# A change to a kernel

A Trainium2 kernel in raw Bass. Each change is traced through the code before it is run; then its result is given, and at the end why.

## The inputs

From the reference program:

~~~python
kernel_name = 'mk_metaformer_d1_conv_nhwc256_r4_9af472'
~~~

The reference program's inputs, by name, type and shape:

~~~text
x: float32 [2, 32, 32, 64]
L0_conv_W_prep: float32 [64, 1280]
L0_conv_b_prep: float32 [1280]
L0_conv_intrinsic: float32 [8, 15, 15, 65]
L0_conv_W_fin: float32 [256, 64]
L0_conv_b_fin: float32 [64]
L0_ffn_Wr: float32 [64, 8]
L0_ffn_br: float32 [8]
L0_ffn_ln_g: float32 [8, 64]
L0_ffn_ln_b: float32 [8, 64]
L0_ffn_W1: float32 [8, 64, 256]
L0_ffn_b1: float32 [8, 256]
L0_ffn_W2: float32 [8, 256, 64]
L0_ffn_b2: float32 [8, 64]
~~~

## The kernel

This version passes the check below. Parts that the changes do not touch are left out, as marked.

~~~python
from contextlib import ExitStack
import concourse.bass as bass
from concourse import mybir
F32 = mybir.dt.float32
F32R = mybir.dt.float32r
I32 = mybir.dt.int32
BF16 = mybir.dt.bfloat16
ALU = mybir.AluOpType
ACT = mybir.ActivationFunctionType
AX = mybir.AxisListType
P = 128
C = 64
NH, HD = 8, 32
WH = 8
WT = WH * WH
NW = 32
NPAIR = NW // 2
NG = NPAIR // 4
TOK = NW * WT
SIDE = 2 * WH - 1
NREL = SIDE * SIDE
NE, HID = 8, 256
EPS_C, EPS_T, EPS_S = 1e-6, 1e-5, 1e-5
QN, Q, K_, KM, V = range(5)
LAG = 16
KINDS = [QN, QN, KM, KM, Q, Q]
def make_plan():
    plan = [(("b1",), 3, 1)] + [(("xt", j), (0, 1, 2, 7)[j], 1) for j in range(NG)]
    def prep(c, n):
        return [(("bd", c, n), 4 + n, 1 if c else 2)]
# ... lines 31 to 89 left out
def metaformer_kernel(nc, x, W_prep, b_prep, rel, rel0, W_fin, b_fin, Wr, br, ln_g, ln_b, W1, b1,
                      W2, b2, out):
    before, at_fill, at_drain = {}, {}, {}
# ... lines 93 to 100 left out
        before[use] = (bank, open_part.pop(bank, drains[bank]))
# ... lines 102 to 104 left out
    with ExitStack() as ctx:
        sem = lambda name: ctx.enter_context(nc.semaphore(name))
        bank_filled = [sem(f"bank{b}_filled") for b in range(8)]
        bank_drained = [sem(f"bank{b}_drained") for b in range(8)]
        PS = [ctx.enter_context(nc.psum_tensor(f"PS{b}", [P, 512], F32)) for b in range(8)]
        def filled(*use):
            return bank_filled[at_fill[use][0]], at_fill[use][1]
        def drained(*use):
            return bank_drained[at_drain[use][0]], at_drain[use][1]
        base = 16640
        arena = ctx.enter_context(nc.sbuf_tensor("arena", [P, (229344 - base - 512) // 4], F32))
        cursor = [base]
        def sb(name, shape, dt=F32, at=None):
            size = 2 if dt == BF16 else 4
            for n in shape[1:]:
                size *= n
            size = -(-size // 32) * 32
            where = at if at is not None else cursor
            t = nc.alloc_sbuf_tensor_at(name, shape, dt, offset=where[0])
            where[0] += size
            return t
        XR = sb("XR", [P, NPAIR, C])
        W2s = sb("W2s", [P, 16, C])
        KT = sb("KT", [P, 2, TOK])
        XC = sb("XC", [P, TOK], F32R)
        WVH = sb("WVH", [P, 256], F32R)
        WVL = sb("WVL", [P, 256], F32R)
        WF = sb("WF", [P, 2, C])
        IDN = sb("IDN", [P, P])
        IDB = sb("IDB", [P, P], BF16)
        ONES2 = sb("ONES2", [P, 32])
        SEL = sb("SEL", [24, 4, P], BF16)
        TRI = sb("TRI", [P, NE, NE], BF16)
        BP = sb("BP", [P, 10])
# ... lines 139 to 141 left out
        LNG = sb("LNG", [P, NE])
        BRB = sb("BRB", [P, NE])
        WRs = sb("WRs", [P, NE])
        WRR = sb("WRR", [P, 2, NE], F32R)
        MV = sb("MV", [P, NPAIR, 2])
        RZ = sb("RZ", [P, 3, NG, 4])
        NHALF = sb("NHALF", [P, 32])
        BNS = sb("BNS", [P, 4, 6])
        tn_at = [cursor[0]]
        TN = sb("TN", [P, NPAIR, 4, 2, WT])
        tm_at = [cursor[0]]
        TM = sb("TM", [P, P, WT])
        bd_at = [[cursor[0]], [cursor[0] + 32768]]
        BD = [sb(f"BD{n}", [P, 2, 4, 1024]) for n in range(2)]
        region = cursor[0]
        XN = sb("XN", [P, NPAIR, 2, C], at=tm_at)
        CEN = sb("CEN", [P, P], at=tm_at)
        LNB = sb("LNB", [C, NE], at=tm_at)
        BFB = sb("BFB", [P, C], at=tm_at)
        RB = sb("RB", [NH, NREL], at=tm_at)
        EB = sb("EB", [NH, WH, SIDE, WH], at=tm_at)
        RS = sb("RS", [P, NPAIR], at=tm_at)
        VE = sb("VE", [P, NPAIR], at=tm_at)
        RA = sb("RA", [P, NPAIR], at=tm_at)
        NB = sb("NB", [P, NPAIR], at=tm_at)
        WS = sb("WS", [P, 1280], at=tm_at)
        REL = sb("REL", [P, 2, 2, NREL], at=tm_at)
        PN = sb("PN", [P, 2, WH, SIDE, WH], at=tm_at)
        W1E = sb("W1E", [C, NE * HID], at=tn_at)
        r_at = [region]
        WHI = sb("WHI", [P, 1024], F32R, at=r_at)
        WLO = sb("WLO", [P, 1024], F32R, at=r_at)
        XS = sb("XS", [P, NW, WT], F32R, at=r_at)
        ab_at = [r_at[0]]
        PM = sb("PM", [P, 2, WH, SIDE, WH], at=r_at)
        BI = sb("BI", [P, 4, WT], at=r_at)
        STG = [sb(f"STG{n}", [P, 2, 1024], at=r_at) for n in range(2)]
        late = [region]
        OR = sb("OR", [P, 8, 4, 2, HD + 1], at=late)
        ON = sb("ON", [P, 4, 2, 4, HD], at=late)
        ONT = sb("ONT", [P, 4, 2, P], at=late)
        VA = sb("VA", [P, 4, 4, 2], at=late)
        VB = sb("VB", [P, 4, 4, 2], at=late)
        RSC = sb("RSC", [P, 4, 4, 2], at=late)
        PX = sb("PX", [P, 4, NE], at=late)
        M1 = sb("M1", [P, 4], at=late)
        WARM = sb("WARM", [P, 1], at=tm_at)
        AR = sb("AR", [P, 4, NE], at=late)
        G3 = sb("G3", [P, 4, 3, NE], BF16, at=late)
        ab_at[0] = max(ab_at[0], late[0])
        SR = [sb(f"SR{n}", [P, 512], at=ab_at) for n in range(3)]
        SQ = [sb(f"SQ{n}", [P, 512], at=ab_at) for n in range(2)]
        BV = [sb(f"BV{n}", [P, NH, 2, HD + 1], at=ab_at) for n in range(3)]
        rest = [ab_at[0]]
        SSB = sb("SSB", [P, 512], at=rest)
        LG = sb("LG", [P, 4, NE], at=rest)
        PR = sb("PR", [P, 4, NE], at=rest)
        Z = sb("Z", [P, 4, C], at=rest)
        Z2 = sb("Z2", [P, 4, 2, C], at=rest)
        CG = sb("CG", [P, 4, NE, NE], at=rest)
        CE = sb("CE", [P, 4, NE, NE], BF16, at=rest)
        assert rest[0] <= 229344, rest
        W1H = sb("W1H", [P, NE * HID], F32R, at=bd_at[0])
        W1L = sb("W1L", [P, NE * HID], F32R, at=bd_at[0])
        X2 = sb("X2", [P, TOK], F32R, at=bd_at[0])
        W1R = sb("W1R", [P, 4, HID], at=bd_at[0])
        GT = sb("GT", [24, TOK], BF16, at=bd_at[0])
        HR = [sb(f"HR{n}", [P, 512], at=bd_at[1]) for n in range(4)]
        GB = [sb(f"GB{n}", [P, 512], at=bd_at[1]) for n in range(2)]
        AC = [sb(f"AC{n}", [P, 512], at=bd_at[1]) for n in range(2)]
        GM = sb("GM", [P, 512], at=bd_at[1])
        scratch = nc.dram_tensor("bias_rows", [NH, WH, SIDE * WH], F32).ap()
        x_in = [sem(f"x_in{j}") for j in range(NG)]
        wprep_in = sem("wprep_in")
        w1e_in = sem("w1e_in")
        lnb_in = sem("lnb_in")
        b1_in = sem("b1_in")
        rel_in = sem("rel_in")
        rel0_in = sem("rel0_in")
        small_in = sem("small_in")
        bias_out = sem("bias_out")
        bias_in = sem("bias_in")
        w1r_in = sem("w1r_in")
        result_out = sem("result_out")
        dve_step = sem("dve_step")
        act_step = sem("act_step")
        pool_step = sem("pool_step")
        consts_ready = sem("consts_ready")
        bd_zeroed = sem("bd_zeroed")
        bv_zeroed = sem("bv_zeroed")
        pm_ready = sem("pm_ready")
        pn_ready = sem("pn_ready")
        bias_rows = sem("bias_rows_ready")
        whi_ready = sem("whi_ready")
        wlo_ready = sem("wlo_ready")
        mv_ready = sem("mv_ready")
        rsc_ready = sem("rsc_ready")
        rz_ready = sem("rz_ready")
        wvh_ready = sem("wvh_ready")
        wvl_ready = sem("wvl_ready")
        xchi_ready = sem("xchi_ready")
        bd_in = [sem(f"bd_in{n}") for n in range(2)]
        half_zeroed = sem("half_zeroed")
        half_spread = sem("half_spread")
        rx_ready = sem("rx_ready")
        xn_ready = sem("xn_ready")
        xn2_ready = sem("xn2_ready")
        xhi_ready = sem("xhi_ready")
        sq_ready = sem("sq_ready")
        on_ready = sem("on_ready")
        wrh_ready = sem("wrh_ready")
        wrr_ready = sem("wrr_ready")
        z2_ready = sem("z2_ready")
        x2hi_ready = sem("x2hi_ready")
        arg_ready = sem("arg_ready")
        tanh_ready = sem("tanh_ready")
        g3_ready = sem("g3_ready")
        w1h_ready = sem("w1h_ready")
        w1l_ready = sem("w1l_ready")
        down_done = sem("down_done")
        gate_done = sem("gate_done")
        sq_used = sem("sq_used")
        xb_ready = sem("xb_ready")
        def moved(c):
            return bd_in[c % 2], 4 * 16 * ((c + 1) // 2)
        block = ctx.enter_context(nc.Block())
        @block.sync
        def _(sp):
            for j in range(NG):
                sp.dma_start(XR[:, 4 * j:4 * j + 4, :], x[:, 4 * j:4 * j + 4, :]).then_inc(x_in[j], 16)
            sp.dma_start(W1E[:, :].rearrange("p (e h) -> p e h", e=NE), W1).then_inc(w1e_in, 16)
            sp.dma_start(WS[0:C, :], W_prep).then_inc(wprep_in, 16)
            sp.dma_start(WS[C:P, :], W_prep).then_inc(wprep_in, 16)
            sp.dma_start(B1[:, :], b1).then_inc(b1_in, 16)
            sp.dma_start(REL[:, :, :, :], rel).then_inc(rel_in, 16)
            for dst, src in ((BP[:, :], b_prep),
                             (B2[:, :], b2), (LNG[0:C, :], ln_g), (LNG[C:P, :], ln_g),
                             (BFB[:, :], b_fin.partition_broadcast(P)),
                             (BRB[:, :], br.partition_broadcast(P)), (WRs[0:C, :], Wr), (WRs[C:P, :], Wr),
                             (WF[:, :, :], W_fin), (W2s[:, :, :], W2)):
                sp.dma_start(dst, src).then_inc(small_in, 16)
            for c in range(1, 6):
                for n in range(4):
                    sp.wait_ge(*drained("bd", c, n))
                if c == 1:
                    sp.wait_ge(bd_zeroed, 2)
                else:
                    sp.wait_ge(*filled("t", 8 * (c - 2) + 7))
                for h in range(4):
                    r = slice(HD * h, HD * h + HD)
                    sp.dma_start(BD[c % 2][r, :, h, :], STG[c % 2][r, :, :]).then_inc(bd_in[c % 2], 16)
                if c == 1:
                    sp.wait_ge(bias_rows, 1)
                    sp.dma_start(scratch, EB[:, :, :, :].rearrange("h j r c -> h j (r c)")).then_inc(bias_out, 16)
                    sp.wait_ge(bias_out, 16)
                    for g in range(2):
                        for oy in range(WH):
                            lo = (WH - 1 - oy) * WH
                            src = scratch[4 * g:4 * g + 4, :, lo:lo + WT].rearrange("h j i -> j h i")
                            r0 = g * C + oy * WH
                            sp.dma_start(BI[r0:r0 + WH, :, :], src).then_inc(bias_in, 16)
            sp.wait_ge(*filled("score", NPAIR // 2 - 1))
            for half in range(2):
                if half:
                    sp.wait_ge(w1l_ready, 4)
                for d in range(2):
                    sp.dma_start(W1R[d * C:d * C + C, :, :], W1[:, 4 * half:4 * half + 4, :]).then_inc(w1r_in, 16)
            for j in range(NG):
                sp.wait_ge(*drained("out", j))
                sp.dma_start(out[:, 4 * j:4 * j + 4, :], XR[:, 4 * j:4 * j + 4, :]).then_inc(result_out, 16)
            sp.wait_ge(result_out, 16 * NG)
        N_SMALL = 10
        NDVE = 3
        @block.gpsimd
        def _(pool):
            n = [0]
            def step(ins):
                n[0] += 1
                ins.then_inc(pool_step, 1)
                pool.wait_ge(pool_step, n[0])
            pool.dma_start(LNB[:, :], ln_b).then_inc(lnb_in, 16)
            pool.dma_start(RB[:, :], rel0).then_inc(rel0_in, 16)
            step(pool.memset(IDN[:, :], 0.0))
            pool.affine_select(out=IDN[:, :], in_=IDN[:, :], compare_op=ALU.not_equal, fill=1.0, base=0,
                               pattern=[[-1, P]], channel_multiplier=1).then_inc(consts_ready, 1)
            step(pool.memset(NHALF[:, :], -0.5))
            step(pool.memset(BD[0][:, 0, 2:4, :], 0.0))
            step(pool.memset(BD[0][:, 1, 0:2, :], 0.0))
            pool.memset(BD[0][:, 1, 2:4, :], 0.0).then_inc(bd_zeroed, 1)
            pool.wait_ge(bd_zeroed, 1)
            pool.wait_ge(whi_ready, 1)
            nc.gpsimd.tensor_tensor(WLO[:, :], WS[:, 0:V * 256], WHI[:, :].bitcast(F32),
                                    ALU.subtract).then_inc(wlo_ready, 1)
            pool.wait_ge(wlo_ready, 1)
            pool.memset(BD[1][:, :, :, :], 0.0).then_inc(bd_zeroed, 1)
            step(pool.memset(CEN[:, :], 0.0))
            step(pool.memset(CEN[0:C, 0:C], -1.0 / WT))
            step(pool.memset(CEN[C:P, C:P], -1.0 / WT))
            pool.wait_ge(consts_ready, 1)
            pool.tensor_tensor(CEN[:, :], CEN[:, :], IDN[:, :], ALU.add).then_inc(consts_ready, 1)
            pool.wait_ge(rel_in, 16)
            for ij in range(WH):
                src = REL[:, 1, :, :].rearrange("p g (r c) -> p g r c", c=SIDE)
                pool.tensor_copy(PM[:, :, ij, :, :], src[:, :, :, WH - 1 - ij:2 * WH - 1 - ij]).then_inc(pm_ready, 1)
            pool.wait_ge(small_in, 16 * N_SMALL)
            pool.wait_ge(xn_ready, NDVE)
            pool.wait_ge(xn2_ready, NG - NDVE)
            nc.gpsimd.tensor_tensor(XR[:, :, :], XR[:, :, :], BFB[:, :].unsqueeze(1).to_broadcast([P, NPAIR, C]),
                                    ALU.add).then_inc(xb_ready, 1)
            pool.wait_ge(xb_ready, 1)
            step(pool.memset(ONES2[:, :], 0.0))
            step(pool.memset(ONES2[0:C, 0:1], 1.0))
            step(pool.memset(ONES2[C:P, 1:2], 1.0))
            step(pool.memset(SEL[:, :, :], 0.0))
            sel = SEL[:, :, :].rearrange("k p (d c) -> k p d c", d=2)
            for part in range(3):
                step(pool.affine_select(out=sel, in_=sel, compare_op=ALU.not_equal, fill=1.0, base=-NE * part,
                                        pattern=[[-2, 4], [-1, 2], [0, C]], channel_multiplier=1))
            step(pool.memset(TRI[:, :, :], 1.0))
            step(pool.affine_select(out=TRI[:, :, :], in_=TRI[:, :, :], compare_op=ALU.is_gt, fill=0.0, base=0,
                                    pattern=[[1, NE], [-1, NE]], channel_multiplier=0))
            pool.tensor_copy(IDB[:, :], IDN[:, :]).then_inc(consts_ready, 1)
            pool.wait_ge(*filled("t", 31))
            pool.wait_ge(*moved(4))
            for m, v in enumerate(BV):
                if m == 2:
                    pool.wait_ge(*moved(5))
                step(pool.memset(v[:, :, :, :], 0.0))
                step(pool.memset(v[0:C, :, 0, HD:HD + 1], 1.0))
                pool.memset(v[C:P, :, 1, HD:HD + 1], 1.0).then_inc(bv_zeroed, 1)
                pool.wait_ge(bv_zeroed, m + 1)
            G = nc.gpsimd
            for t in range(NPAIR + 12):
                j, r = divmod(t - 6, 4)
                if r == 0 and 0 <= j < NG:
                    pool.wait_ge(*drained("st", j))
                    vb = VB[:, :, :, :].rearrange("p q h g -> p (q h g)")
                    step(G.tensor_scalar(vb, vb, 0.0, 1.0 / (WT - 1), ALU.max, ALU.mult))
                    step(G.tensor_scalar(vb, vb, EPS_S, None, ALU.add))
                    if j >= 1:
                        pool.wait_ge(on_ready, 4 * j)
                    G.tensor_tensor(RSC[:, :, :, :].rearrange("p q h g -> p (q h g)"), vb, NHALF[:, :],
                                    ALU.pow).then_inc(rsc_ready, 1)
                j, r = divmod(t - 12, 4)
                if r == 0 and 0 <= j < NG:
                    pool.wait_ge(mv_ready, j + 1)
                    pool.wait_ge(rsc_ready, min(j + 2, NG))
                    v, r1, r2 = MV[:, 4 * j:4 * j + 4, 1], RZ[:, 0, j, :], RZ[:, 1, j, :]
                    work = RZ[:, 2, j, :]
                    step(G.tensor_scalar(work, v, EPS_T, None, ALU.add))
                    G.tensor_tensor(r1, work, NHALF[:, 0:4], ALU.pow).then_inc(rz_ready, 1)
                    pool.wait_ge(rz_ready, 3 * j + 1)
                    step(G.tensor_tensor(work, r1, r1, ALU.mult))
                    step(G.tensor_tensor(work, work, v, ALU.mult))
                    step(G.tensor_scalar(work, work, EPS_T, None, ALU.add))
                    G.tensor_tensor(r2, work, NHALF[:, 0:4], ALU.pow).then_inc(rz_ready, 1)
                    pool.wait_ge(rz_ready, 3 * j + 2)
                    G.tensor_tensor(work, work, r2, ALU.mult).then_inc(rz_ready, 1)
                    pool.wait_ge(rz_ready, 3 * j + 3)
        @block.tensor
        def _(pe):
            def begin(*use):
                bank, count = before[use]
                if count:
                    pe.wait_ge(bank_drained[bank], count)
                return PS[bank]
            def end(ins, *use):
                ins.then_inc(bank_filled[at_fill[use][0]], 1)
            def shift_bias(experts):
                for e in experts:
                    for c in range(2):
                        m = nc.tensor.matmul(PS[3][:, 2 * e + c:2 * e + c + 1],
                                             W1E[:, e * HID + c * P:e * HID + c * P + P],
                                             LNB[:, e:e + 1], start=True, stop=True)
                return m
# ... lines 417 to 430 left out
            def centred(j):
                if j == 0:
                    pe.wait_ge(consts_ready, 2)
                ps = begin("xc", j)
                for n in range(4):
                    m = nc.tensor.matmul(ps[:, n * P:n * P + P],
                                         XN[:, 4 * j + n, :, :].rearrange("p d c -> p (d c)"), CEN[:, :],
                                         start=True, stop=True)
                end(m, "xc", j)
            def keys(g, s):
                ps = begin("k", g, s)
                end(project(ps, K_, g, XS[:, 8 * s:8 * s + 8, :]), "k", g, s)
            def project(ps, kind, g, moving):
                col = kind * 256 + g * P
                nc.tensor.matmul(ps[:, :], WHI[:, col:col + P], moving, start=True, stop=False)
                return nc.tensor.matmul(ps[:, :], WLO[:, col:col + P], moving, start=False, stop=True)
            pe.wait_ge(whi_ready, 1)
            pe.wait_ge(wlo_ready, 1)
            def prep(c, n):
                g, s = divmod(n, 2)
                half = c % 2
                if KINDS[c] == Q:
                    w0 = 16 * half + 8 * s
                    moving = XS[:, w0:w0 + 8, :]
                else:
                    moving = XS[:, 16 * s:16 * s + 16, 32 * half:32 * half + 32]
                ps = begin("bd", c, n)
                end(project(ps, KINDS[c], g, moving), "bd", c, n)
            def pattern(tile):
                c, i = divmod(tile, 8)
                table = PN if c < 2 else PM
                slot = BD[c % 2]
                if tile == 0:
                    pe.wait_ge(half_spread, 2)
                elif tile == 4:
                    for n in range(4):
                        pe.wait_ge(*drained("bd", 0, n))
                elif i == 0:
                    pe.wait_ge(*moved(c))
                ps = begin("t", tile)
                for u in range(4):
                    local = 4 * i + u
                    fy, fx = divmod(32 * (c % 2) + local, WH)
                    for g in range(2):
                        rows = table[:, g, fx, WH - 1 - fy:2 * WH - 1 - fy, :].rearrange("p a b -> p (a b)")
                        moving = slot[:, g, :, 32 * local:32 * local + 32]
                        m = nc.tensor.matmul(ps[g * C:g * C + C, u * P:u * P + P], rows, moving,
                                             start=True, stop=True)
                end(m, "t", tile)
            for n in (0, 2, 1, 3):
                if n < 2:
# ... lines 482 to 484 left out
            end(shift_bias(range(5, NE)), "b1")
            pe.wait_ge(pn_ready, 1)
            for c in range(4):
                if c == 2:
                    pe.wait_ge(pm_ready, WH)
                for i in range(8):
                    pattern(8 * c + i)
# ... lines 492 to 499 left out
            def values(t):
                ps = begin("v", t)
                nc.tensor.matmul(ps[:, 0:256], XC[:, t * P:t * P + P], WVH[:, :], start=True, stop=False)
                end(nc.tensor.matmul(ps[:, 0:256], XC[:, t * P:t * P + P], WVL[:, :], start=False, stop=True), "v", t)
# ... lines 504 to 524 left out
            def weighted(t):
                pe.wait_ge(*drained("score", t))
                pe.wait_ge(*drained("v", t))
                ps = begin("o", t)
                for h in range(4):
                    for g in range(2):
                        dst = ps[g * C:g * C + C, h * 66:h * 66 + 66]
                        m = nc.tensor.matmul(dst, SR[t % 3][:, (2 * h + g) * C:(2 * h + g) * C + C],
                                             BV[t % 3][:, 4 * g + h, :, :].rearrange("p w d -> p (w d)"),
                                             start=True, stop=True)
                end(m, "o", t)
            def squares(t):
                q = t % 4
                pe.wait_ge(sq_ready, t + 1)
                last = q == 3
                ps = begin("ss", t // 4) if last else begin("ss part", t)
                m = nc.tensor.matmul(ps[32 * q:32 * q + 32, :], ONES2[:, :], SQ[t % 2][:, :], start=True, stop=True)
                m.then_inc(bank_filled[4] if last else sq_used, 1)
            def hidden(n):
                u, r = divmod(n, 4)
                j, ep = divmod(u, 4)
                c, d = divmod(r, 2)
                col = (2 * ep + d) * HID + c * P
                ps = begin("h", n)
                nc.tensor.matmul(ps[:, :], W1H[:, col:col + P], X2[:, j * 512:j * 512 + 512], start=True, stop=False)
                end(nc.tensor.matmul(ps[:, :], W1L[:, col:col + P], X2[:, j * 512:j * 512 + 512],
                                     start=False, stop=True), "h", n)
            def down(u, c):
                ep = u % 4
                pe.wait_ge(*drained("h", 4 * u + 2 * c))
                pe.wait_ge(*drained("h", 4 * u + 2 * c + 1))
                ps = begin("e part", u) if c == 0 else PS[before[("e", u)][0]]
                for d in range(2):
                    m = nc.tensor.matmul(ps[d * C:d * C + C, :], W2s[:, 2 * (2 * ep + d) + c, :],
                                         HR[(2 * c + d) % 4][:, :], start=(c == 0), stop=(c == 1),
                                         skip_group_check=True)
                m.then_inc(down_done if c == 0 else bank_filled[before[("e", u)][0]], 1)
# ... lines 562 to 639 left out
                    elif kind == "h":
                        if a == 0:
                            pe.wait_ge(w1h_ready, NE)
                            pe.wait_ge(w1l_ready, NE)
                        if a % 16 == 0:
                            pe.wait_ge(*drained("x2", a // 16))
                        hidden(a)
                    elif kind == "e part":
                        down(a, 0)
                    elif kind == "e":
                        down(a, 1)
                    elif kind == "out":
                        pe.wait_ge(gate_done, 3 * a + 3)
                        ps = begin("out", a)
                        for q in range(4):
                            m = nc.tensor.transpose(ps[:, q * P:q * P + P], AC[a % 2][:, q * P:q * P + P], IDN[:, :])
                        end(m, "out", a)
        def weight_steps(t):
            return {9: (0, 1), 10: (2, 3), 13: (4, 5), 14: (6, 7)}.get(t, ())
        def twice(x):
            return x.unsqueeze(1).to_broadcast([P, 2, C])
        def token_order(c, dst):
            return dst if KINDS[c] == Q else dst.rearrange("p (o w) -> p w o", w=NW)
        def spread_first(engine, add, heads):
            engine.wait_ge(bd_zeroed, 1)
            engine.wait_ge(half_zeroed, 1)
            for part in range(2):
                tokens = slice(16 * part, 16 * part + 16)
                for n in (0, 2, 1, 3):
                    g, s = divmod(n, 2)
                    if part == 0:
                        engine.wait_ge(*filled("bd", 0, n))
                    for h in heads:
                        r = slice(HD * h, HD * h + HD)
                        dst = token_order(0, BD[0][r, g, h, :])[:, 16 * s:16 * s + 16, tokens]
                        last = add(dst, PS[4 + n][r, :].rearrange("p (w o) -> p w o", w=16)[:, :, tokens],
                                   BP[r, 2 * KINDS[0] + g:2 * KINDS[0] + g + 1])
                    if part:
                        last.then_inc(bank_drained[4 + n], 1)
                    elif n == 3:
                        last.then_inc(half_spread, 1)
        def stage(engine, add, c, n):
            g, s = divmod(n, 2)
            if c >= 3:
                engine.wait_ge(*moved(c - 2))
            engine.wait_ge(*filled("bd", c, n))
            bias = BP[:, 2 * KINDS[c] + g:2 * KINDS[c] + g + 1]
            if KINDS[c] == Q:
                last = add(STG[c % 2][:, g, 512 * s:512 * s + 512], PS[4 + n][:, :], bias)
            else:
                last = add(token_order(c, STG[c % 2][:, g, :])[:, 16 * s:16 * s + 16, :],
                           PS[4 + n][:, :].rearrange("p (w o) -> p w o", w=16), bias)
            last.then_inc(bank_drained[4 + n], 1)
        def move_tn(engine, copy, tile, g):
            o0 = 4 * tile
            engine.wait_ge(*filled("t", tile))
            for w in range(2):
                src = PS[tile % 4][g * C:g * C + C, :].rearrange("p (o h t w) -> p w o h t", o=4, h=4, w=2)[:, w]
                last = copy(TN[w * C:w * C + C, :, :, g, o0:o0 + 4].rearrange("p t h o -> p o h t"), src)
            last.then_inc(bank_drained[tile % 4], 1)
        @block.scalar
        def _(act):
            A = nc.scalar.activation
            def act_spread(dst, src, bias):
                return A(dst, src, ACT.Identity, bias=bias)
            act.wait_ge(x_in[0], 16)
            A(WARM[:, :], XR[:, 0, 0:1], ACT.Gelu)
            act.wait_ge(wprep_in, 32)
            A(WHI[:, :], WS[:, 0:V * 256], ACT.Copy).then_inc(whi_ready, 1)
            act.wait_ge(rx_ready, 1)
            for j in range(NDVE, NG):
                for n in range(4 * j, 4 * j + 4):
                    last = A(XN[:, n, :, :], twice(XR[:, n, :]), ACT.Identity, scale=RS[:, n:n + 1], bias=NB[:, n:n + 1])
                last.then_inc(xn2_ready, 1)
            for j in range(NG):
                act.wait_ge(*filled("xt", j))
                A(XS[:, 8 * j:8 * j + 8, :].rearrange("p w o -> p (w o)"), PS[before[("xt", j)][0]][:, :],
                  ACT.Copy).then_inc(xhi_ready, 1)
            act.wait_ge(small_in, 16 * N_SMALL)
            spread_first(act, act_spread, range(2))
            A(WVH[:, :], WS[:, V * 256:], ACT.Copy).then_inc(wvh_ready, 1)
            A(WRR[:, 0, :], WRs[:, :], ACT.Copy).then_inc(wrh_ready, 1)
            for tile in range(32):
                c, i = divmod(tile, 8)
                if c < 2:
                    move_tn(act, lambda dst, src: A(dst, src, ACT.Copy), tile, 0)
                if c == 0:
                    if i >= 4 or i % 2 == 0:
                        stage(act, act_spread, 1 + i // 4, i % 4)
                    continue
                if i % 2 == 0:
                    stage(act, act_spread, c + 2, i // 2)
                    continue
                b = 4 + (i // 2 + 2) % 4
                if c == 1:
                    j = i // 2
                    act.wait_ge(*filled("xc", j))
                    A(XC[:, 512 * j:512 * j + 512], PS[b][:, :], ACT.Copy).then_inc(xchi_ready, 1)
                elif c >= 2:
                    g, s = i % 4 // 2, 2 * (c - 2) + i // 4
                    act.wait_ge(*filled("k", g, s))
                    A(KT[:, g, 512 * s:512 * s + 512], PS[b][:, :], ACT.Identity,
                      bias=BP[:, 2 * K_ + g:2 * K_ + g + 1]).then_inc(bank_drained[b], 1)
            def hidden_act(n):
                u, r = divmod(n, 4)
                ep = u % 4
                c, d = divmod(r, 2)
                col = 2 * (2 * ep + d) + c
                act.wait_ge(*filled("h", n))
                if n >= 4:
                    u0, c0 = divmod(n // 2 - 2, 2)
                    if c0:
                        act.wait_ge(*filled("e", u0))
                    else:
                        act.wait_ge(down_done, u0 + 1)
                b = n % 3
                A(HR[n % 4][:, :], PS[b][:, :], ACT.Gelu, bias=B1P[:, col:col + 1]).then_inc(bank_drained[b], 1)
            def high_half(t):
                j, r = divmod(t - 14, 4)
                if r == 0 and 0 <= j < NG:
                    act.wait_ge(*filled("x2", j))
                    A(X2[:, 512 * j:512 * j + 512], PS[6][:, :], ACT.Copy).then_inc(x2hi_ready, 1)
            def router_tanh(t):
                j, r = divmod(t - 16, 4)
                if r == 0 and 0 <= j < NG:
                    act.wait_ge(arg_ready, j + 1)
                    A(PX[:, :, :], AR[:, :, :], ACT.Tanh).then_inc(tanh_ready, 1)
            for t in range(LAG + 4 * NG + 1):
                if t < NPAIR:
                    for tv in ([0, 1] if t == 0 else [t + 1]):
                        if tv >= NPAIR:
                            continue
                        if tv < 3:
                            act.wait_ge(bv_zeroed, tv + 1)
                        else:
                            act.wait_ge(*filled("o", tv - 3))
                        act.wait_ge(*filled("v", tv))
                        for w in range(2):
                            last = A(BV[tv % 3][w * C:w * C + C, :, w, 0:HD],
                                     PS[6][w * C:w * C + C, 0:256].rearrange("p (h d) -> p h d", h=NH), ACT.Copy)
                        last.then_inc(bank_drained[6], 1)
                        if t == 0 and tv == 0:
                            continue
# ... lines 783 to 788 left out
                if 1 <= t <= NPAIR:
# ... lines 790 to 795 left out
                    A(OR[:, a % 8, :, :, :].rearrange("p h w d -> p (h w d)"), PS[2 + a % 2][:, 0:264],
                      ACT.Copy).then_inc(bank_drained[2 + a % 2], 1)
                if 5 <= t and (t - 5) % 4 == 0 and (t - 5) // 4 < NG:
                    j = (t - 5) // 4
# ... lines 800 to 803 left out
                    act.wait_ge(*filled("ss", j))
                    A(SSB[:, :], PS[4][:, :], ACT.Copy).then_inc(bank_drained[4], 1)
                j, r = divmod(t - 10, 4)
                if r == 0 and 0 <= j < NG:
                    for half in range(2):
# ... lines 809 to 811 left out
                        for q in range(2):
                            src = PS[7 - 2 * half][:, 2 * q * P:2 * q * P + 2 * P].rearrange("p (w g o) -> p g w o", w=2, g=2)
                            last = A(ONT[:, 2 * half + q, :, :].rearrange("p g (w o) -> p g w o", w=2), src, ACT.Copy)
                        last.then_inc(bank_drained[7 - 2 * half], 1)
                for e in weight_steps(t):
                    if e % 4 == 0:
                        act.wait_ge(w1r_in, 32 * (e // 4 + 1))
                    A(W1H[:, e * HID:e * HID + HID], W1R[:, e % 4, :], ACT.Copy,
                      scale=LNG[:, e:e + 1]).then_inc(w1h_ready, 1)
                u = t - LAG
                if 0 <= u < 4 * NG:
                    if u == 0:
                        act.wait_ge(*filled("score", NPAIR - 1))
                        act.wait_ge(*drained("b1"))
                for n in range(4 * u, 4 * u + 4):
                    if n == 4 * u + 2:
                        high_half(t)
                        router_tanh(t)
                    if 0 <= u < 4 * NG:
                        hidden_act(n)
                if 1 <= u <= 4 * NG:
                    if u >= 3:
                        act.wait_ge(*drained("e", u - 3))
                    act.wait_ge(*filled("gb", u - 1))
                    A(GB[(u - 1) % 2][:, :], PS[5][:, :], ACT.Copy).then_inc(bank_drained[5], 1)
                j, r = divmod(t - 16, 4)
                if r == 0 and 0 <= j < NG:
                    act.wait_ge(*filled("gt", j))
                    A(GT[:, 512 * j:512 * j + 512], PS[6][0:24, 0:256].bitcast(BF16),
                      ACT.Copy).then_inc(bank_drained[6], 1)
        @block.vector
        def _(dve):
            n = [0]
            def step(ins):
                n[0] += 1
                ins.then_inc(dve_step, 1)
                dve.wait_ge(dve_step, n[0])
            V_ = nc.vector
            def inverse_root(y, v, work):
                step(V_.tensor_scalar(y.bitcast(I32), v.bitcast(I32), -0.5, float(0x5F3759DF), ALU.mult, ALU.add))
                for _ in range(3):
                    step(V_.scalar_tensor_tensor(out=work, in0=y, scalar=-0.5, in1=y, op0=ALU.mult, op1=ALU.mult))
                    step(V_.tensor_tensor(work, work, v, ALU.mult))
                    step(V_.scalar_tensor_tensor(out=y, in0=work, scalar=1.5, in1=y, op0=ALU.add, op1=ALU.mult))
            def moments(xin, j):
                for q in range(4):
                    last = V_.bn_stats(BNS[:, q, :], xin[:, q, :])
                step(last)
                for q in range(4):
                    last = V_.bn_aggr(MV[:, 4 * j + q, :], BNS[:, q, :])
                return last
            def normalise(dst, xin, root, j):
                for q in range(4):
                    last = V_.tensor_scalar(dst(q), xin(q), MV[:, 4 * j + q, 0:1], root(q), ALU.subtract, ALU.mult)
                return last
            V_.memset(BD[0][:, 0, 0:2, :], 0.0).then_inc(half_zeroed, 1)
            for j in range(NG):
                dve.wait_ge(x_in[j], 16)
                step(moments(XR[:, 4 * j:4 * j + 4, :], j))
            step(V_.tensor_scalar(VE[:, :], MV[:, :, 1], EPS_C, None, ALU.add))
            inverse_root(RS[:, :], VE[:, :], RA[:, :])
            V_.scalar_tensor_tensor(out=NB[:, :], in0=MV[:, :, 0], scalar=-1.0, in1=RS[:, :], op0=ALU.mult,
                                    op1=ALU.mult).then_inc(rx_ready, 1)
            for j in range(NDVE):
                normalise(lambda q: XN[:, 4 * j + q, :, :], lambda q: twice(XR[:, 4 * j + q, :]),
                          lambda q: RS[:, 4 * j + q:4 * j + q + 1], j).then_inc(xn_ready, 1)
            for j in range(NG):
                dve.wait_ge(xhi_ready, j + 1)
                lo = XS[C:P, 8 * j:8 * j + 8, :].rearrange("p w o -> p (w o)")
                b = before[("xt", j)][0]
                V_.tensor_tensor(lo, PS[b][C:P, :], lo.bitcast(F32), ALU.subtract).then_inc(bank_drained[b], 1)
            dve.wait_ge(rel_in, 16)
            for oj in range(WH):
                src = REL[:, 0, :, ::-1].rearrange("p g (y c) -> p g y c", c=SIDE)
                last = V_.tensor_copy(PN[:, :, oj, :, :], src[:, :, :, WH - 1 - oj:2 * WH - 1 - oj])
            last.then_inc(pn_ready, 1)
            def dve_spread(dst, src, bias):
                return V_.tensor_scalar(dst, src, bias, None, ALU.add)
            dve.wait_ge(small_in, 16 * N_SMALL)
            spread_first(dve, dve_spread, range(2, 4))
            dve.wait_ge(rel0_in, 16)
            for oj in range(WH):
                src = RB[:, ::-1].rearrange("p (y c) -> p y c", c=SIDE)
                last = V_.tensor_copy(EB[:, oj, :, :], src[:, :, WH - 1 - oj:2 * WH - 1 - oj])
            last.then_inc(bias_rows, 1)
            dve.wait_ge(b1_in, 16)
            dve.wait_ge(*filled("b1"))
            V_.tensor_tensor(B1P[:, :], PS[3][:, 0:16], B1[:, :], ALU.add).then_inc(bank_drained[3], 1)
            dve.wait_ge(wvh_ready, 1)
            V_.tensor_tensor(WVL[:, :], WS[:, V * 256:], WVH[:, :].bitcast(F32), ALU.subtract).then_inc(wvl_ready, 1)
            dve.wait_ge(wrh_ready, 1)
            V_.tensor_tensor(WRR[:, 1, :], WRs[:, :], WRR[:, 0, :].bitcast(F32), ALU.subtract).then_inc(wrr_ready, 1)
            for c in range(4):
                for i in range(8):
                    tile = 8 * c + i
                    if c < 2:
                        move_tn(dve, V_.tensor_copy, tile, 1)
                        if tile in (1, 3):
                            stage(dve, dve_spread, 1, tile)
                        if c == 1 and i % 2:
                            j = i // 2
                            b = 4 + (j + 2) % 4
                            dve.wait_ge(xchi_ready, j + 1)
                            lo = XC[C:P, 512 * j:512 * j + 512]
                            V_.tensor_tensor(lo, PS[b][C:P, :], lo.bitcast(F32),
                                             ALU.subtract).then_inc(bank_drained[b], 1)
                    else:
                        i0 = 4 * (tile - 16)
                        if tile == 16:
                            dve.wait_ge(xb_ready, 1)
                            dve.wait_ge(bias_in, 16 * 16)
                            dve.wait_ge(*filled("t", 15))
                            dve.wait_ge(wvl_ready, 1)
                        dve.wait_ge(*filled("t", tile))
                        bias = BI[:, :, i0:i0 + 4].rearrange("p h i -> p i h").unsqueeze(3)
                        V_.tensor_tensor(TM[:, :, i0:i0 + 4].rearrange("p (h w) i -> p i h w", h=4),
                                         PS[tile % 4][:, :].rearrange("p (i h w) -> p i h w", i=4, h=4),
                                         bias.to_broadcast([P, 4, 4, NW]), ALU.add)\
                            .then_inc(bank_drained[tile % 4], 1)
            dve.wait_ge(*drained("t", 15))
            for t in range(LAG + 4 * NG + 3):
                u = t - LAG - 2
                if 0 <= u < 4 * NG:
                    j, ep = divmod(u, 4)
                    if ep == 0 and j >= 2:
                        dve.wait_ge(*filled("out", j - 2))
                    dve.wait_ge(*drained("gb", u))
                    dve.wait_ge(*filled("e", u))
                    if u >= 2:
                        dve.wait_ge(gate_done, u - 1 - (u - 1) // 4)
                    b = 3 + u % 2
                    dst = AC[j % 2] if ep == 0 else GM
                    ins = V_.scalar_tensor_tensor(out=dst[:, :], in0=PS[b][:, :], scalar=B2[:, ep:ep + 1],
                                                  in1=GB[u % 2][:, :], op0=ALU.add, op1=ALU.mult)
                    ins.then_inc(bank_drained[b], 1)
                    if ep:
                        dve.wait_ge(*drained("e", u))
                        V_.tensor_tensor(AC[j % 2][:, :], AC[j % 2][:, :], GM[:, :], ALU.add).then_inc(gate_done, 1)
                j, r = divmod(t - LAG - 6, 4)
                if r == 0 and 0 <= j < NG:
                    y = XR[:, 4 * j:4 * j + 4, :]
                    dve.wait_ge(*filled("out", j))
                    parts = PS[6][:, :].rearrange("p (q d c) -> p q d c", q=4, d=2)
                    step(V_.tensor_tensor(y, parts[:, :, 0, :], y, ALU.add))
                    V_.tensor_tensor(y, parts[:, :, 1, :], y, ALU.add).then_inc(bank_drained[6], 1)
                if t < NPAIR:
                    if t == 0:
                        dve.wait_ge(*filled("t", 31))
                        dve.wait_ge(*moved(4))
                    if t >= 3:
                        dve.wait_ge(*filled("o", t - 3))
                        dve.wait_ge(sq_ready, t - 2)
                    dve.wait_ge(*filled("score", t))
                    dst = SR[t % 3][:, :]
                    V_.tensor_tensor(dst, PS[t % 2][:, :], TN[:, t, :, :, :].rearrange("p h g o -> p (h g o)"),
                                     ALU.add).then_inc(bank_drained[t % 2], 1)
                for e in weight_steps(t - 1):
                    dve.wait_ge(w1h_ready, e + 1)
                    cols = slice(e * HID, e * HID + HID)
                    V_.scalar_tensor_tensor(out=W1L[:, cols], in0=W1R[:, e % 4, :], scalar=LNG[:, e:e + 1],
                                            in1=W1H[:, cols].bitcast(F32), op0=ALU.mult,
                                            op1=ALU.subtract).then_inc(w1l_ready, 1)
                j, r = divmod(t - 6, 4)
                if r == 0 and 0 <= j < NG:
                    q0 = (4 * j) % 8
                    dve.wait_ge(*drained("o", 4 * j + 3))
                    sums = OR[:, q0:q0 + 4, :, :, HD].rearrange("p q h w -> p q (h w)")
# ... lines 979 to 1064 left out
def kernel(**inputs):
# ... lines 1066 to 1068 left out
    a = {k: np.asarray(v) for k, v in inputs.items()}
    rel = a["L0_conv_intrinsic"].reshape(2, 4, NREL, 1 + 2 * HD)
    arrays = {
        "x": a["x"].reshape(2, 4, WH, 2, 2, WH, C).transpose(4, 2, 5, 0, 1, 3, 6).reshape(P, NPAIR, C),
        "W_prep": a["L0_conv_W_prep"],
        "b_prep": a["L0_conv_b_prep"].reshape(10, P).T,
        "rel": rel[..., 1:].reshape(2, 4, NREL, 2, HD).transpose(1, 4, 3, 0, 2).reshape(P, 2, 2, NREL),
        "rel0": rel[..., 0].reshape(NH, NREL),
        "W_fin": a["L0_conv_W_fin"].reshape(2, P, C).transpose(1, 0, 2),
        "b_fin": a["L0_conv_b_fin"],
# ... lines 1079 to 1089 left out
    args = [nc.dram_tensor(f"in_{k}", v.shape, mybir.dt.from_np(v.dtype), kind="ExternalInput").ap()
            for k, v in arrays.items()]
    out = nc.dram_tensor("out", (P, NPAIR, C), F32, kind="ExternalOutput").ap()
    metaformer_kernel(nc, *args, out)
    r = run_bass_kernel_spmd(nc, [{f"in_{k}": v for k, v in arrays.items()}], core_ids=[0])
    y = np.asarray(r.results[0]["out"]).reshape(2, WH, WH, 2, 4, 2, C)
    return np.ascontiguousarray(y.transpose(3, 4, 1, 5, 0, 2, 6).reshape(2, 32, 32, C))
~~~

## The check

Each version is built for the chip and then run in the instruction-level simulator with its race detector on. The run must end, and the outputs must be finite and agree with the reference within bounds. A version can fail by a data race, a semaphore race, a deadlock, NaN or inf, wrong values, a read of memory that it has not written, or a refusal by the build. The simulator fills memory that was never written with NaN and refuses most reads of bytes that still belong to an earlier tile.

## Change 1, to the kernel above

~~~diff
--- before.py
+++ after.py
@@ -216,7 +216,8 @@
         w1e_in = sem("w1e_in")
         lnb_in = sem("lnb_in")
         b1_in = sem("b1_in")
-        rel_in = sem("rel_in")
+        reln_in = sem("reln_in")
+        relm_in = sem("relm_in")
         rel0_in = sem("rel0_in")
         small_in = sem("small_in")
         bias_out = sem("bias_out")
@@ -270,10 +271,11 @@
             for j in range(NG):
                 sp.dma_start(XR[:, 4 * j:4 * j + 4, :], x[:, 4 * j:4 * j + 4, :]).then_inc(x_in[j], 16)
             sp.dma_start(W1E[:, :].rearrange("p (e h) -> p e h", e=NE), W1).then_inc(w1e_in, 16)
+            sp.dma_start(REL[:, 0, :, :], rel[:, 0, :, :]).then_inc(reln_in, 16)
             sp.dma_start(WS[0:C, :], W_prep).then_inc(wprep_in, 16)
             sp.dma_start(WS[C:P, :], W_prep).then_inc(wprep_in, 16)
             sp.dma_start(B1[:, :], b1).then_inc(b1_in, 16)
-            sp.dma_start(REL[:, :, :, :], rel).then_inc(rel_in, 16)
+            sp.dma_start(REL[:, 1, :, :], rel[:, 1, :, :]).then_inc(relm_in, 16)
             for dst, src in ((BP[:, :], b_prep),
                              (B2[:, :], b2), (LNG[0:C, :], ln_g), (LNG[C:P, :], ln_g),
                              (BFB[:, :], b_fin.partition_broadcast(P)),
@@ -339,7 +341,7 @@
             step(pool.memset(CEN[C:P, C:P], -1.0 / WT))
             pool.wait_ge(consts_ready, 1)
             pool.tensor_tensor(CEN[:, :], CEN[:, :], IDN[:, :], ALU.add).then_inc(consts_ready, 1)
-            pool.wait_ge(rel_in, 16)
+            pool.wait_ge(relm_in, 16)
             for ij in range(WH):
                 src = REL[:, 1, :, :].rearrange("p g (r c) -> p g r c", c=SIDE)
                 pool.tensor_copy(PM[:, :, ij, :, :], src[:, :, :, WH - 1 - ij:2 * WH - 1 - ij]).then_inc(pm_ready, 1)
@@ -704,6 +706,11 @@
                 return A(dst, src, ACT.Identity, bias=bias)
             act.wait_ge(x_in[0], 16)
             A(WARM[:, :], XR[:, 0, 0:1], ACT.Gelu)
+            act.wait_ge(reln_in, 16)
+            for oj in range(WH):
+                src = REL[:, 0, :, ::-1].rearrange("p g (y c) -> p g y c", c=SIDE)
+                last = A(PN[:, :, oj, :, :], src[:, :, :, WH - 1 - oj:2 * WH - 1 - oj], ACT.Copy)
+            last.then_inc(pn_ready, 1)
             act.wait_ge(wprep_in, 32)
             A(WHI[:, :], WS[:, 0:V * 256], ACT.Copy).then_inc(whi_ready, 1)
             act.wait_ge(rx_ready, 1)
@@ -880,20 +887,10 @@
                 lo = XS[C:P, 8 * j:8 * j + 8, :].rearrange("p w o -> p (w o)")
                 b = before[("xt", j)][0]
                 V_.tensor_tensor(lo, PS[b][C:P, :], lo.bitcast(F32), ALU.subtract).then_inc(bank_drained[b], 1)
-            dve.wait_ge(rel_in, 16)
-            for oj in range(WH):
-                src = REL[:, 0, :, ::-1].rearrange("p g (y c) -> p g y c", c=SIDE)
-                last = V_.tensor_copy(PN[:, :, oj, :, :], src[:, :, :, WH - 1 - oj:2 * WH - 1 - oj])
-            last.then_inc(pn_ready, 1)
             def dve_spread(dst, src, bias):
                 return V_.tensor_scalar(dst, src, bias, None, ALU.add)
             dve.wait_ge(small_in, 16 * N_SMALL)
             spread_first(dve, dve_spread, range(2, 4))
-            dve.wait_ge(rel0_in, 16)
-            for oj in range(WH):
-                src = RB[:, ::-1].rearrange("p (y c) -> p y c", c=SIDE)
-                last = V_.tensor_copy(EB[:, oj, :, :], src[:, :, WH - 1 - oj:2 * WH - 1 - oj])
-            last.then_inc(bias_rows, 1)
             dve.wait_ge(b1_in, 16)
             dve.wait_ge(*filled("b1"))
             V_.tensor_tensor(B1P[:, :], PS[3][:, 0:16], B1[:, :], ALU.add).then_inc(bank_drained[3], 1)
@@ -908,6 +905,12 @@
                         move_tn(dve, V_.tensor_copy, tile, 1)
                         if tile in (1, 3):
                             stage(dve, dve_spread, 1, tile)
+                        if tile == 4:
+                            dve.wait_ge(rel0_in, 16)
+                            for oj in range(WH):
+                                src = RB[:, ::-1].rearrange("p (y c) -> p y c", c=SIDE)
+                                last = V_.tensor_copy(EB[:, oj, :, :], src[:, :, WH - 1 - oj:2 * WH - 1 - oj])
+                            last.then_inc(bias_rows, 1)
                         if c == 1 and i % 2:
                             j = i // 2
                             b = 4 + (j + 2) % 4
~~~

### Trace

1. The diff, hunk by hunk.
 - Semaphores: `rel_in` is replaced by `reln_in` and `relm_in`.
 - sync: the single REL load becomes two. `REL[:, 0]` is issued before the two WS loads, and `REL[:, 1]` after B1.
 - gpsimd: the wait before the PM copies becomes `relm_in` 16.
 - scalar: eight copies REL[:, 0] -> PN with `pn_ready`, between the WARM activation and the `wprep_in` wait.
 - vector: the PN block and its `rel_in` wait go. The EB block (`rel0_in`, RB -> EB, `bias_rows`) leaves its place before `b1_in`.
 - vector: the EB block returns inside `if c < 2` at tile 4, after `move_tn`.

2. Do the two loads cover REL, and does each reader wait for its own half? REL is [128, 2, 2, 225], and `rel` has the same shape from the host reshape. Index 0 on dim 1 gives 450 floats per partition on both sides, and index 1 the other 450. Partitions stay in dim 0. Scalar reads index 0 after `act.wait_ge(reln_in, 16)`. Pool reads index 1 after `pool.wait_ge(relm_in, 16)`. Each semaphore has one DMA and one increment of 16, so no other DMA can fill the count. The Trainium skill (DMA: Bandwidth & Descriptors) says only the full 16 means that all the data has landed, and both waits ask for 16. No printed line still uses `rel_in`.

3. Are the scalar copies legal and of the right shape? For oj=0 the source is `src[:, :, :, 7:15]`, for oj=3 it is 4:12, for oj=7 it is 0:8; all lie inside 15 columns. The source has free dims g (2, step 225), y (15, step -15) and c (8, step -1). The destination `PN[:, :, oj, :, :]` is [128, 2, 15, 8]. That is three free dims, the same number as the scalar `move_tn` copies. Both operands are fp32 in SBUF, and scalar reads and writes SBUF. The skill names no sign limit for scalar steps; the ports take start-and-step patterns. Copy on fp32 leaves the values as they were, so PN equals the former contents. Copy is also used with Gelu elsewhere on this engine, and table loads are placed by the compiler.

4. Does one increment on the eighth copy cover all eight? The PN copies are adjacent instructions on scalar, with `last.then_inc(pn_ready, 1)`. The skill's TensorE page calls the scalar queue strict FIFO, and the increment fires on completion of the eighth. Count 1 meets `pe.wait_ge(pn_ready, 1)`, which precedes tile 0. The removed vector block held the only other increment, so `pn_ready` has a single producer.

5. Does early writing of PN hit live bytes? In the `tm_at` chain, offsets from TM's start are: XN 0 to 8192, CEN to 8704, LNB to 8736, BFB to 8992, RB (900 rounded to 928) to 9920, EB 3840 to 13760, RS/VE/RA/NB 256 to 14016, WS 5120 to 19136, REL 3616 to 22752, PN 7680 to 30432, WARM to 30464. TM spans 32768, so all are disjoint from one another and inside TM. The only alias is TM itself. PN's early write overlaps no earlier tensor.

6. The TM write at tile 16 used to follow the PN writes on the same engine. What orders it now? Vector executes `dve.wait_ge(*filled("t", 15))` first. PE reached tile 15 after `pn_ready`, which scalar raised after its PN writes and REL[:, 0] reads. That chain covers both the cross-engine WAW and the WAR, and the PE reads of PN in tiles 0 to 15. The WARM write is earlier on scalar and is covered by the same chain. REL[:, 1] is read by pool, and pool raises `xb_ready` afterwards; vector waits for it at tile 16. The reln DMA is covered through scalar, the relm DMA through pool.

7. Can the new scalar wait close a cycle? Sync issues reln_in's DMA after the x and W1E loads, with no wait in front. Scalar then goes on to WHI and `whi_ready`; pool waits for that before WLO. All are delayed, but none feeds the reln load. Vector's `rx_ready` comes from moments and waits only on x_in. No cycle.

8. The moved EB block. At vector tile 4 the order is: `move_tn` for tile 4, wait `rel0_in` 16, eight copies, `bias_rows` 1. Sync at c=1 first waits for drained bd 1,0..3, whose vector parts are stages at tiles 1 and 3, and for `bd_zeroed` 2. It then issues the four BD[1] loads, and only then waits `bias_rows`. Could vector need something behind that wait to reach tile 4? It needs filled t,4. PE pattern(4) asks for bd 0 drained, from `spread_first`, and a bank drained by the tile 0 moves. The first `moved` in `pattern` is moved(1) at tile 8, whose loads are issued before the `bias_rows` wait. pe lines around the prep calls are left out, but no printed wait before tile 4 points at later sync work. `rel0_in` is issued by pool at its start. After `bias_rows`, sync issues scratch, waits for bias_out, then the 16 BI loads; moved(2) for tile 16 follows with no dependence on vector's tile 16.

9. EB and RB lifetimes. RB is loaded by pool and read at tile 4; EB is written at tile 4 and read by the scratch DMA. TM overwrites both at tile 16, after `bias_in` 256 = 16 DMAs of 16. These DMAs follow bias_out 16, which follows `bias_rows`. So the EB read has ended and the RB reads are complete. BI also has its values before the first add. Python names: `src`, `last` and `oj` are rebound, while `j`, `b` and `tile` are untouched.

10. Did the removed vector waits guard anything else? `rel_in` covered REL only, now covered by steps 2 and 6. Removing the two blocks makes `spread_first` and `b1_in` come sooner; each has its own waits (`small_in`, `bd_zeroed`, `half_zeroed`, filled bd, filled b1). The bank increments keep their per-engine order: the xt subtracts, spread, B1P on bank 3, then tiles. TN over W1E: vector still waits filled b1 before tile 0, and scalar waits for filled t,0, which PE issues after b1.

11. Weighing. No fault emerges: counts, shapes and lifetimes agree, and the semaphore total grows by one. The riskiest new access is scalar's write of PN under TM, closed by `pn_ready` into PE and `dve.wait_ge(*filled("t", 15))`. What remains is the left-out PE lines and the reversed source on scalar. The forecast is a pass.

Verdict before the run: it passes the check (chance of passing: 90 in 100).

### Result

The version passed the check.

## Why change 1 passed

A near version failed with a semaphore race:

~~~text
SemaphoreRace: Activation (I-1899) waits for semaphore $124 rel_in >= 16, which can be met by SP (I-146) (incremented it to 16) and also by SP (I-150) (incremented it to 32): on hardware the wait may pass after either.
~~~

From that version to this one:

~~~diff
--- before.py
+++ after.py
@@ -217,5 +217,6 @@
         lnb_in = sem("lnb_in")
         b1_in = sem("b1_in")
-        rel_in = sem("rel_in")
+        reln_in = sem("reln_in")
+        relm_in = sem("relm_in")
         rel0_in = sem("rel0_in")
         small_in = sem("small_in")
@@ -271,9 +272,9 @@
                 sp.dma_start(XR[:, 4 * j:4 * j + 4, :], x[:, 4 * j:4 * j + 4, :]).then_inc(x_in[j], 16)
             sp.dma_start(W1E[:, :].rearrange("p (e h) -> p e h", e=NE), W1).then_inc(w1e_in, 16)
-            sp.dma_start(REL[:, 0, :, :], rel[:, 0, :, :]).then_inc(rel_in, 16)
+            sp.dma_start(REL[:, 0, :, :], rel[:, 0, :, :]).then_inc(reln_in, 16)
             sp.dma_start(WS[0:C, :], W_prep).then_inc(wprep_in, 16)
             sp.dma_start(WS[C:P, :], W_prep).then_inc(wprep_in, 16)
             sp.dma_start(B1[:, :], b1).then_inc(b1_in, 16)
-            sp.dma_start(REL[:, 1, :, :], rel[:, 1, :, :]).then_inc(rel_in, 16)
+            sp.dma_start(REL[:, 1, :, :], rel[:, 1, :, :]).then_inc(relm_in, 16)
             for dst, src in ((BP[:, :], b_prep),
                              (B2[:, :], b2), (LNG[0:C, :], ln_g), (LNG[C:P, :], ln_g),
@@ -341,5 +342,5 @@
             pool.wait_ge(consts_ready, 1)
             pool.tensor_tensor(CEN[:, :], CEN[:, :], IDN[:, :], ALU.add).then_inc(consts_ready, 1)
-            pool.wait_ge(rel_in, 32)
+            pool.wait_ge(relm_in, 16)
             for ij in range(WH):
                 src = REL[:, 1, :, :].rearrange("p g (r c) -> p g r c", c=SIDE)
@@ -706,5 +707,5 @@
             act.wait_ge(x_in[0], 16)
             A(WARM[:, :], XR[:, 0, 0:1], ACT.Gelu)
-            act.wait_ge(rel_in, 16)
+            act.wait_ge(reln_in, 16)
             for oj in range(WH):
                 src = REL[:, 0, :, ::-1].rearrange("p g (y c) -> p g y c", c=SIDE)
~~~

The riskiest point is scalar's early read of `REL[:, 0, :, ::-1]`, because REL now arrives by two DMAs. The line that keeps it right is `sp.dma_start(REL[:, 0, :, :], rel[:, 0, :, :]).then_inc(reln_in, 16)`, paired with `act.wait_ge(reln_in, 16)`. One DMA alone can meet that wait.

In the near version both loads incremented `rel_in`, and scalar waited for 16. The message names that wait as Activation (I-1899), which SP (I-146) or SP (I-150) could meet. Those are likely the loads of halves 0 and 1, in issue order.

The rule comes from the message and from the Trainium skill (DMA: Bandwidth & Descriptors). The writes of DMAs in flight together are not ordered, and parts of their increments can add up to 16 before either has fully landed. PN could then be built from stale bytes on a chip; not run. Pool's old wait for 32 needed both full increments, so the message does not blame it. It became `relm_in` 16 only because the semaphore was split.

PN's reuse under TM is held by `pn_ready` into PE and `dve.wait_ge(*filled("t", 15))`. EB's later write is held by the chain `bias_rows`, `bias_out`, `bias_in`. The kernel before the change had one REL load, so its `rel_in` 16 was unambiguous.

The trace in hindsight. Step 2 decided it: each semaphore has one DMA and one increment of 16, which is exactly what the near version lacked. Recounted: REL's halves are 450 floats per partition each, the TM chain ends at 30464 of 32768 bytes, and 16 BI loads give 256. Step 8 rested partly on left-out PE lines around the prep calls. The pass settles in the simulator that the moved EB block closes no cycle, and that the reversed source is accepted on scalar. Neither is settled for the chip.

To carry over. When one DMA is split in two so that a reader can start after the first half, check that the early reader's wait cannot be filled by the second DMA; a count of 16 on a semaphore shared by both does not name the first, unless the second's increment is ordered after the wait or after the first's increment.
